# A change to a kernel

A Trainium2 kernel in raw Bass. Each change is traced through the code before it is run; then its result is given, and at the end why.

## The inputs

From the reference program:

~~~python
kernel_name = 'mk_conv_preact_d2_conv_nchw64_r2_44e20b'
~~~

The reference program's inputs, by name, type and shape:

~~~text
x: float32 [2, 32, 48, 48]
L0_conv_W1: float32 [16, 32]
L0_conv_b1: float32 [16]
L0_conv_a1: float32 [1]
L0_conv_W2: float32 [16, 32]
L0_conv_b2: float32 [16]
L0_conv_a2: float32 [1]
L0_conv_Wa: float32 [32, 32]
L0_conv_ba: float32 [32]
L0_conv_aa: float32 [1]
L0_conv_Wd: float32 [32, 32, 3, 3]
L0_conv_bd: float32 [32]
~~~

## The kernel

This version passes the check below. Parts that the changes do not touch are left out, as marked.

~~~python
from contextlib import ExitStack
import concourse.bass as bass
import concourse.mybir as mybir
import numpy as np
F32 = mybir.dt.float32
F32R = mybir.dt.float32r
ALU = mybir.AluOpType
ACT = mybir.ActivationFunctionType
AX = mybir.AxisListType
B, C, H, W = 2, 32, 48, 48
CR = C // 2
Q = H * W
HL, WL = H // 2, W // 2
L = HL * WL
HALF = L // 2
ROWS = 8
CHUNK = ROWS * W
NCH = Q // CHUNK
# ... lines 19 to 23 left out
TPC = 3
JW = W // TPC
NT = B * NCH * TPC
NG = B * NCH
# ... lines 28 to 30 left out
KP = WL + 1
PT = (HL + 2) * KP + 2
KROWS = 5
KB = 5
KEYS = [KROWS * KP] * 4 + [(HL - 4 * KROWS) * KP]
# ... lines 36 to 39 left out
COLS = 30
# ... lines 41 to 54 left out
BLOCKS = NCH + 2
TILE = ROWS * JW
SLOTS = TPC + 2
BLOCK = SLOTS * TILE
NEAR = 3
SHIFTS = [(0, 3), (-1, 3), (1, 2)]
IM2COL = len(SHIFTS) + 3
EMPTIES = {"mean": "dve", "bias_2": "dve", "bias_1": "dve", "bias_a": "dve", "conv2": "dve", "conv1": "dve", "emb": "dve", "ek": "act", "norm": "dve", "inorm": "dve", "zn": "act", "d1": "act",
           "d2": "dve"}
BEFORE = [
    ("xs", 0, (0,)), ("mean", 0, (0,)), ("weights", 0, (0,)), ("bias_2", 0, (0,)), ("conv2", 0, (0, 1)),
# ... lines 66 to 88 stand in the diff
    before = [(name, b, k) for name, b, parts in BEFORE for k in parts]
    starts = [(first + int(k * pace), name, b, k) for name, b, n, first, pace in SPREAD for k in range(n)]
    starts.sort(key=lambda job: job[0])
    gaps = {}
    for eng in ("pe", "act", "dve", "pool"):
        gaps[eng] = {}
# ... lines 95 to 103 stand in the diff
def sums_done(b, name, jb):
    return NSUMS * b + SUMS[name] + SUMS_EVERY[name] * jb + 1
def program(nc, x, params, dct, x1_copy, out):
    before, gaps, behind = side_jobs()
    steps = TPC * NG + BEGIN
    ordered = before + [job for s in range(steps) for n in range(3) for job in gaps["pe"].get((s, n), [])] + behind
# ... lines 110 to 116 left out
    def emptied(n):
        eng = emptier(plan[n])
        return eng, sum(emptier(job) == eng for job in plan[:n + 1])
    with ExitStack() as ctx:
        def sb(name, shape, dt=F32):
# ... lines 122 to 143 left out
        bias = sb("bias", [128, B, 3])
# ... lines 145 to 148 left out
        bd = sb("bd", [128, 2])
        bd6 = sb("bd6", [128, 1])
# ... lines 151 to 159 left out
        vh = sb("vh", [128, Q], F32R)
        vl = sb("vl", [128, Q], F32R)
        vr = sb("vr", [128, Q], F32R)
        v2 = sb("v2", [128, Q])
        wh = [sb(f"wh{b}", [128, L], F32R) for b in range(B)]
        wl = [sb(f"wl{b}", [128, L], F32R) for b in range(B)]
        wr = [sb(f"wr{b}", [128, L], F32R) for b in range(B)]
# ... lines 167 to 172 left out
        with ExitStack() as over:
# ... lines 174 to 180 left out
            mimg = tmp("mimg", [96, BLOCKS * BLOCK], F32R)
# ... lines 182 to 184 left out
            emb = tmp("emb", [128, HL * KP])
# ... lines 186 to 188 left out
        zn = sb("zn", [W, C, H])
        xr = [sb(f"xr{b}", [2 * H, C // 2 * W]) for b in range(B)]
        d1 = sb("d1", [2 * H, C // 2 * W])
# ... lines 192 to 201 left out
        s_vh = sems("match_high_in", NCH)
        s_vl = sems("match_low_in", NCH)
        s_vr = sems("match_ninth_in", NCH)
# ... lines 205 to 213 left out
        s_bd6 = sem("output_bias")
# ... lines 215 to 225 left out
        s_slant = sem("slanted")
        s_sign = sem("slope_signs")
        s_zero = sem("operands_zeroed")
        s_bd = sem("output_bias_in")
        s_apart = sems("odd_taps_zeroed")
# ... lines 231 to 236 left out
        s_xres = sems("x_plus_bias")
# ... lines 238 to 240 left out
        s_dup = sems("match_blocks_doubled")
        s_wimg = sems("ref_image")
# ... lines 243 to 245 left out
        s_sq = sems("squares")
        s_inv = sems("inverse_norms")
        s_wsc = sems("keys_scaled")
        s_whi = sems("keys_high")
        s_w = sems("keys_ready")
# ... lines 251 to 264 left out
        s_x1 = sems("x1_rows")
# ... lines 266 to 272 left out
        def F(ap):
            return ap.bitcast(F32)
# ... lines 275 to 280 left out
        def wait_emptied(eng, name, b, i):
            who, count = emptied(misc_no[name, b, i])
            eng.wait_ge(s_free[who], count)
        def group(eng, name, b, i):
            n = misc_no[name, b, i]
            eng.wait_ge(s_mf, n + 1)
# ... lines 287 to 300 stand in the diff
            eng.wait_ge(s_wim[B - 1], 16 * IM2COL)
        def perform(jobs, handlers):
            for name, b, i in jobs:
                if name in handlers:
                    handlers[name](b, i)
        def x1(b):
            return v2[x1_rows(b), :]
        def x1_rows(b):
            return slice(2 * C * b, 2 * C * b + C)
# ... lines 310 to 314 left out
        def keys_at(tile, row, n, shift=0):
            at = (row + 1) * KP + 1 + shift
            return nt[:, tile, at:at + n]
        def queries(src, t, jb):
            at = CHUNK * t + TILE * jb
            return src[:, at:at + TILE]
        def match_rows_at(slot, blk, row):
            return BLOCK * blk + TILE * slot + JW * row
# ... lines 323 to 332 left out
        def add_pair(eng, k, which):
            place, dr = place_of(k)
            at = (dr + 1) * KP + 1
            dst = nt[:, COLS + 2 * (k % 2) + which, :]
# ... lines 337 to 341 left out
        def store(eng, b, i, t):
            wait_emptied(eng, "d2", b, i)
            dst = out[b].rearrange("(g p t) k l -> g t k p l", g=2, t=2)
            eng.dma_start(dst[i, t], res[b][H * t:H * (t + 1), CHUNK * i:CHUNK * (i + 1)]
                          .rearrange("k (p l) -> k p l", l=W)).then_inc(s_out, 16)
        def copied_by_act(k, blk):
            return blk % 2 or k >= NG - LAG and blk == KB - 1
        def wait_copied(eng, m):
            k, blk = m // KB, m % KB
            early, late = min(k, NG - LAG), max(k - (NG - LAG), 0)
            if copied_by_act(k, blk):
                eng.wait_ge(s_ya, 2 * early + 3 * late + blk // 2 + 1)
            else:
                eng.wait_ge(s_yd, 3 * early + 2 * late + blk // 2 + 1)
        @block.sync
        def _(sp):
            def load_x(b, quarters):
                src = x[b].rearrange("c h w -> c (h w)")
                for r in quarters:
                    sp.dma_start(x4[b][C * r:C * (r + 1), :],
                                 src[:, QUARTER * r:QUARTER * (r + 1)]).then_inc(s_x4[b], 16)
            def im2col(image, at, row, size, full, last, cols, done):
                pitch = image.shape[1]
                for k, (dx, n) in enumerate(SHIFTS):
                    src = image[32 * k:32 * k + CR, at + dx:at + dx + size]
                    src = bass.AP(src.tensor, src.offset, [[pitch, CR], [row, n], [1, size]])
                    dst = full[3 * CR * k:3 * CR * k + n * CR, cols]
                    sp.dma_start(dst, src).then_inc(done, 16)
                at = at + 2 * row + SHIFTS[2][0]
                src = image[64:64 + CR, at:at + size]
                for n in range(3):
                    sp.dma_start(last[CR * n:CR * (n + 1), cols], src).then_inc(done, 16)
            def ref_patches(b):
                sp.wait_ge(s_const, 6)
                sp.wait_ge(s_wimg[b], 2)
# ... lines 377 to 394 stand in the diff
            def embedding(b):
                wait_emptied(sp, "emb", b, 1)
                if b:
                    sp.wait_ge(s_mf, misc_no["ek", b - 1, 1] + 1)
                for n in range(4):
                    size = HL // 4 * KP
                    for q in range(4):
                        sp.dma_start(emb[C * n:C * (n + 1), size * q:size * (q + 1)],
                                     emq[C * q:C * (q + 1), size * n:size * (n + 1)]).then_inc(s_emb[b], 16)
            def output_weights():
                sp.wait_ge(s_wdin, 1)
                for u in range(2):
                    for v in range(2):
                        for si in range(u + 1):
                            for sj in range(v + 1):
                                tap = 3 * (0 if si else u + 1) + (0 if sj else v + 1)
                                k, n = C * (2 * u + v), C * (2 * si + sj)
                                sp.dma_start(wdf[k:k + C, n:n + C],
                                             params[0:C, P_WD + C * tap:P_WD + C * (tap + 1)]).then_inc(s_wdin, 16)
            def row_after(b):
                for jb in range(TPC):
                    sp.wait_ge(s_pn, TPC * NCH * b + jb + 1)
                    if b:
                        sp.wait_ge(s_add, sums_done(b - 1, "z5", jb))
                    sp.dma_start(nt[0:128 - JW, DOWN0 + jb, :], nt[JW:128, P0 + jb, :]).then_inc(s_down0[jb], 16)
            def row_before(b):
                for jb in range(TPC):
                    sp.wait_ge(s_pn, TPC * (NCH * (b + 1) - 1) + jb + 1)
                    if b:
                        sp.wait_ge(s_add, sums_done(b - 1, "z0", jb))
                    sp.dma_start(nt[JW:128, UP5 + jb, :], nt[0:128 - JW, P5 + jb, :]).then_inc(s_up5[jb], 16)
            load_x(0, range(2))
            load_x(1, range(4))
            sp.dma_start(b1[:, :], bass.AP(params.tensor, params.offset + P_B1, [[0, 6], [NP, CR], [1, 2]])).then_inc(s_b1, 16)
            output_weights()
            for b in range(B):
                sp.dma_start(bd[x1_rows(b), :], params[64:64 + C, P_BD:P_BD + 2]).then_inc(s_bd, 16)
# ... lines 432 to 440 stand in the diff
            embedding(0)
            ref_patches(1)
            for t in range(3):
                match_patches(1, t)
            row_before(0)
            row_after(1)
            match_patches(1, 3)
            embedding(1)
            match_patches(1, 4)
            match_patches(1, 5)
# ... lines 451 to 457 stand in the diff
                pairs = x1_copy[b].rearrange("(p t) (h w) -> t h p w", t=2, w=W)
                for t in range(2):
                    dst = xr[b][H * t:H * (t + 1), :].rearrange("h (p w) -> h p w", w=W)
                    sp.dma_start(dst, pairs[t]).then_inc(s_xr[b], 16)
            for i in range(2):
                store(sp, 0, i, 0)
                store(sp, 0, i, 1)
            for i in range(2):
                store(sp, B - 1, i, 0)
            sp.wait_ge(s_out, 16 * 4 * B)
        @block.gpsimd
        def _(pool):
# ... lines 470 to 479 left out
            for blk, row in ((0, 0), (BLOCKS - 1, ROWS - 1)):
                at = match_rows_at(1, blk, row)
                link(pool.memset(F(strided(mimg[:, :], at, (TILE, TPC), (1, JW))), 0.0))
            link(pool.memset(F(strided(mimg[32:64, :], match_rows_at(0, 0, 0), (BLOCK, BLOCKS), (JW, ROWS))), 0.0))
            at = match_rows_at(TPC + 1, 0, 0) + JW - 1
            pool.memset(F(strided(mimg[64:96, :], at, (BLOCK, BLOCKS), (JW, ROWS))), 0.0).then_inc(s_const, 2)
# ... lines 486 to 493 left out
            def pooled(b, _):
                pool.wait_ge(s_x4[b], 16 * 4)
                v = x4[b][:, :].rearrange("p (i u j v) -> p i u j v", u=2, j=WL, v=2)
                if b:
                    pool.wait_ge(s_mf, misc_no["conv2", b - 1, 1] + 1)
# ... lines 499 to 501 left out
                pool.tensor_tensor(x2[:, :].rearrange("p (i j) -> p i j", j=WL), v[:, :, 0, :], v[:, :, 1, :],
                                   ALU.add).then_inc(s_x2[b], 1)
# ... lines 504 to 508 left out
            def mean(b, _):
                inverse_root(gm[b][:, :], mhalf[:, :], s_var[b], s_root[b])
            def squares(b, _):
                pool.wait_ge(s_const, 6)
                pool.wait_ge(s_wimg[b], 2)
                if b:
                    pool.wait_ge(s_mf, misc_no["norm", b - 1, 0] + 1)
                n = L + 2 * WL
                src = wimg[32:64, 0:n]
                pool.tensor_tensor(sq[32:64, 1:1 + n], src, src, ALU.mult).then_inc(s_sqp[b], 1)
# ... lines 519 to 521 left out
                pool.tensor_tensor(sv, sv, sq[0:96, 1 + 2 * WL:1 + 2 * WL + L], ALU.add).then_inc(s_sv[b], 1)
# ... lines 523 to 527 left out
            def inverse_norms(b, _):
                wait_emptied(pool, "norm", b, 0)
                pool.tensor_tensor(nrm[:, 6:12], nrm[:, 0:6], mhalf[0:96, 0:1].to_broadcast([96, 6]),
                                   ALU.pow).then_inc(s_inv[b], 1)
                pool.wait_ge(s_inv[b], 1)
            def pair(k, which):
                if k >= 2:
# ... lines 535 to 543 stand in the diff
                                   nt[:, one, (row1 + 1) * KP + 1:(row1 + 1) * KP + 1 + n],
                                   nt[:, other, (row2 + 1) * KP + 1:(row2 + 1) * KP + 1 + n],
                                   ALU.add).then_inc(s_add, 1)
                pool.wait_ge(s_add, sums_done(b, name, jb))
                if name in TURNED and jb and (b < B - 1 or name != "z5"):
                    pair(NCH * b + TURNED.index(name), jb - 1)
            def wrapped_sums(b, jb):
                for n in (2 * jb, 2 * jb + 1):
                    name, at = ("z5", "z0")[n // TPC], n % TPC
# ... lines 553 to 556 left out
                    else:
                        pool.wait_ge(s_up5[at], 16 * (b + 1))
                        total(b, "z0", at, PAIR0[b] + at, 0, PAIR0[b] + at, 0, UP5 + at, -1, HL)
            def row_sums(g, jb):
# ... lines 561 to 563 left out
                pool.wait_ge(s_pn, TPC * g + jb + 1)
                if t == 1:
                    total(b, "pair0", jb, PAIR0[b] + jb, -1, P0 + jb, -1, P1 + jb, 0, HL + 1)
                elif t == 2:
                    pool.wait_ge(s_down0[jb], 16 * (b + 1))
                    total(b, "z1", jb, P0 + jb, 0, PAIR0[b] + jb, -1, P2 + jb, 1, HL)
                elif t == 3:
                    if b and jb == 0:
                        pool.wait_ge(s_zt, KB * (NCH * (b - 1) + 5))
                        pool.memset(nt[:, P1:P5, 0:KP], 0.0).then_inc(s_edge, 1)
                        pool.wait_ge(s_edge, b)
                    total(b, "pair2", jb, P2 + jb, -1, P2 + jb, -1, P3 + jb, 0, HL + 1)
                    total(b, "z2", jb, P1 + jb, -1, P2 + jb, 0, P1 + jb, -1, HL)
                elif t == 4:
                    total(b, "z3", jb, P2 + jb, -1, P2 + jb, -1, P4 + jb, 1, HL)
                elif t == 5:
                    total(b, "pair4", jb, P4 + jb, -1, P4 + jb, -1, P5 + jb, 0, HL + 1)
                    total(b, "z4", jb, P3 + jb, -1, P4 + jb, 0, P3 + jb, -1, HL)
# ... lines 582 to 588 stand in the diff
            output_weights()
            pool.wait_ge(s_wd, 1)
            for s in range(steps):
                if s < NT:
                    row_sums(s // TPC, s % TPC)
                if s >= TPC * NCH and s // TPC % NCH == 0:
                    wrapped_sums(s // TPC // NCH - 1, s % TPC)
# ... lines 596 to 599 left out
        def _(pe):
# ... lines 601 to 613 left out
            def mean(b, _):
# ... lines 615 to 620 left out
            def bias_2(b, _):
# ... lines 622 to 624 left out
            def bias_1(b, _):
                pe.wait_ge(s_wb1[b], 1)
                o = misc("bias_1", b, 0)
                nc.tensor.matmul(o[0:96, 0:1], wb1[b][0:C, 0, :], gm[b][0:C, 0:1], start=True, stop=True).then_inc(s_mf, 1)
            def bias_a(b, _):
                pe.wait_ge(s_wsf[b], 1)
                o = misc("bias_a", b, 0)
                nc.tensor.matmul(o[:, 0:1], wsf[:, :], gm[b][0:C, 0:1], start=True, stop=True).then_inc(s_mf, 1)
            def conv2(b, i):
# ... lines 634 to 641 left out
            def conv1(b, i):
# ... lines 643 to 647 left out
            def embed(b, i):
# ... lines 649 to 656 left out
            def embed_turned(b, i):
# ... lines 658 to 660 left out
                for k, blk in enumerate(range(4) if i == 0 else range(4, 5)):
                    n, at = KEYS[blk], KROWS * KP * blk
# ... lines 663 to 665 left out
            def norm(b, _):
# ... lines 667 to 673 left out
            def inverse_norms(b, i):
                pe.wait_ge(s_inv[b], 1)
                o = misc("inorm", b, i)
                for n in range(3):
                    last = nc.tensor.matmul(o[:, 96 * n:96 * (n + 1)],
                                            nrm[:, 6 + 3 * i + n:7 + 3 * i + n].to_broadcast([96, 128]), ident[0:96, 0:96],
                                            start=True, stop=True)
                last.then_inc(s_mf, 1)
# ... lines 682 to 695 stand in the diff
                last.then_inc(s_sc, 1)
            def turn(k, blk):
                b = k // NCH
                n, r = KEYS[blk], KROWS * blk
                m = KB * k + blk
                if blk == 0:
                    if k < NG - 2:
                        pe.wait_ge(s_pair, 2 * (k + 1))
                    else:
                        pe.wait_ge(s_other, 2 * (k - NG + 3))
# ... lines 706 to 714 left out
                first, second = COLS + 2 * (k % 2), COLS + 2 * (k % 2) + 1
# ... lines 716 to 721 left out
            def values(k, blk):
                b, n = k // NCH, KEYS[blk]
                wait_copied(pe, KB * k + blk)
                if blk == 0:
                    if k % NCH == 0:
                        wait_emptied(pe, "ek", b, 1)
# ... lines 728 to 733 left out
            def x1_turned(b, i):
                part = x1_rows(b)
                pe.wait_ge(s_xd[b], i + 1)
                o = misc("zn", b, i)
                for k in range(16):
                    at = W * (16 * i + k)
                    last = nc.tensor.transpose(o[0:W, C * k:C * (k + 1)], xd[part, at:at + W], ident[part, part])
                last.then_inc(s_mf, 1)
            def cosine_w(b, i):
                pe.wait_ge(s_cos, 16)
                wait_emptied(pe, "zn", b, 2)
# ... lines 745 to 759 left out
            handlers = {"idle": identities, "mean": mean, "bias_2": bias_2, "bias_1": bias_1, "bias_a": bias_a, "conv2": conv2, "conv1": conv1,
# ... lines 761 to 809 left out
        def _(act):
            def zeros():
                act.wait_ge(s_const, 2)
                def zero(dst, done):
                    shape = list(dst.shape)
                    one = strided(ones[0:shape[0], :], 0, *[(0, n) for n in shape[1:]])
                    nc.scalar.activation(dst, one, ACT.Copy, scale=0.0).then_inc(done, 1)
                zero(nt[:, 0:COLS, 0:KP], s_tiles)
                zero(nt[:, 0:COLS, PT - KP - 2:], s_tiles)
                zero(strided(nt[:, 0, :], KP, (PT, DOWN0), (KP, HL)), s_tiles)
                for b in range(B):
                    zero(wr[b][:, :], s_zero)
                zero(vr[:, :], s_zero)
            def match_high(b, i):
# ... lines 824 to 830 stand in the diff
                    act.wait_ge(s_msp[b], i - 1)
                nc.scalar.activation(mhi[:, i % 2, :], mst[:, i % 2, :], ACT.Copy, scale=lows[0:96, 0:1]).then_inc(s_mhi[b], 1)
# ... lines 833 to 839 stand in the diff
                dims = (BLOCK, n), (JW, ROWS), (1, JW - 1)
                nc.scalar.activation(strided(mimg[64:96, :], match_rows_at(TPC + 1, first, 0), *dims),
                                     F(strided(mimg[64:96, :], match_rows_at(1, first, 0) + 1, *dims)),
                                     ACT.Copy).then_inc(s_after[b], 1)
            def ninth_taps(b, t):
# ... lines 845 to 856 stand in the diff
                wait_emptied(act, ("bias_1", "bias_2", "bias_a")[which], b, 0)
                if k >= 2:
                    wait_emptied(act, *convs[k - 2])
                nc.scalar.activation(slanted[0:rows, k % 2, :], o[0:rows, 0:HALF], ACT.Identity,
                                     bias=sbias[0:rows, b, which:which + 1],
                                     scale=par[0:rows, P_A1 + which:P_A1 + which + 1]).then_inc(s_slant, 1)
            def embed_turned(b, i):
                o = group(act, "ek", b, i)
                n, first, blocks = (KEYS[0], 0, 4) if i == 0 else (KEYS[4], 4, 1)
# ... lines 866 to 868 left out
            def squares(b, _):
# ... lines 870 to 876 left out
            def keys_high(b, i):
                if b == 0:
                    act.wait_ge(s_zero, 3)
                cols = slice(HALF * i, HALF * (i + 1))
                act.wait_ge(s_wsc[b], i + 1)
                nc.scalar.activation(wh[b][:, cols], wim[:, cols], ACT.Copy).then_inc(s_whi[b], 1)
                wait_emptied(act, "inorm", b, i)
                nc.scalar.activation(wr[b][0:48, cols], wim8[0:48, cols], ACT.Copy).then_inc(s_whi[b], 1)
            def exp(t):
                g, jb = t // TPC, t % TPC
# ... lines 887 to 889 left out
                if g >= NCH:
                    act.wait_ge(s_zt, KB * (g - NCH + 1))
                nc.scalar.activation(strided(nt[:, tile_of(g, jb), :], KP + 1, (KP * HL // 2, 2), (KP, HL // 2), (1, WL)),
                                     strided(scores_of(t)[:, 0, :], 0, (512, 2), (WL, HL // 2), (1, WL)), ACT.Exp,
                                     bias=negm[:, t % 2:t % 2 + 1], accum_out=psm[:, t % 2:t % 2 + 1]).then_inc(s_ex, 1)
# ... lines 895 to 899 left out
            def sums_copied(k, blk):
# ... lines 901 to 904 left out
                else:
                    act.wait_ge(s_mf, misc_no["norm", B - 1, 0] + 1)
                nc.scalar.activation(strided(yf[0:n, blk, :], 0, (1, TPC), (W, ROWS), (TPC, JW)), planes(sums_bank(m), n),
                                     ACT.Copy).then_inc(s_ya, 1)
            def x1_turned(b, i):
                if i == 0:
                    if b:
                        act.wait_ge(s_mf, misc_no["d1", b - 1, 1] + 1)
# ... lines 913 to 917 left out
            def x1_normalise(b, i):
# ... lines 919 to 923 left out
                rows, cols = x1_rows(b), slice(Q // 3 * i, Q // 3 * (i + 1))
                nc.scalar.activation(xd[rows, cols], x1(b)[:, cols], ACT.Identity, bias=mv2[rows, 2:3],
                                     scale=mv2[rows, 3:4]).then_inc(s_xd[b], 1)
            def cosine_w(b, i):
                if emptier(("d1", b, i)) != "act":
                    return
                o = group(act, "d1", b, i)
# ... lines 931 to 937 stand in the diff
                        "x1n": x1_normalise, "zn": x1_turned, "d1": cosine_w}
            for r in (2, 3):
                src = x[0].rearrange("c h w -> c (h w)")
                nc.scalar.dma_start(x4[0][C * r:C * (r + 1), :],
                                    src[:, QUARTER * r:QUARTER * (r + 1)]).then_inc(s_x4[0], 16)
            nc.scalar.dma_start(par[0:96, :], params[0:96, :]).then_inc(s_par, 16)
            nc.scalar.dma_start(par[96:128, 0:P_A1], params[0:C, 0:P_A1]).then_inc(s_par, 16)
# ... lines 945 to 969 left out
        def _(dve):
# ... lines 971 to 978 left out
            def statistics(b, _):
# ... lines 980 to 982 left out
                if b:
                    dve.wait_ge(s_mf, misc_no["mean", b - 1, 0] + 1)
                link(nc.vector.bn_aggr(mv[:, :], bnst[:, :, :]))
                nc.vector.scalar_tensor_tensor(out=mv[:, 1:2], in0=mv[:, 0:1], scalar=mv[:, 0:1], in1=mv[:, 1:2],
                                               op0=ALU.mult, op1=ALU.add).then_inc(s_stat[b], 1)
            def mean(b, _):
# ... lines 989 to 1013 left out
            def weights(b, _):
# ... lines 1015 to 1046 left out
            def edges(image, row, rows, ready):
                nc.vector.memset(strided(image[32:64, :], row, (row, rows)), 0.0).then_inc(ready, 1)
                nc.vector.memset(strided(image[64:96, :], 1, (row, rows)), 0.0).then_inc(ready, 1)
            def prelu(name, b, i, rows, which, dst):
# ... lines 1051 to 1054 left out
                nc.vector.scalar_tensor_tensor(out=dst, in0=o[0:rows, 0:HALF].rearrange("p (h w) -> p h w", w=w),
                                               scalar=bias[0:rows, b, which:which + 1],
                                               in1=slanted[0:rows, k % 2, :].rearrange("p (h w) -> p h w", w=w),
                                               op0=ALU.add, op1=ALU.max).then_inc(s_free["dve"], 1)
            def ref_image(b, i):
# ... lines 1060 to 1063 left out
                at = WL + 1 + HALF * i
                prelu("conv2", b, i, 96, 1, wimg[:, at:at + HALF].rearrange("p (h w) -> p h w", w=WL))
                if i == 1:
                    wait_emptied(dve, "conv2", b, 1)
                    edges(wimg[:, WL:], WL, HL, s_wimg[b])
            def match_rows(b, i):
                if i >= 2:
                    dve.wait_ge(s_msp[b], i - 1)
                elif b:
                    dve.wait_ge(s_msp[b - 1], ROWS - 1 + i)
                rows = mst[:, i % 2, :].rearrange("p (h w) -> p h w", w=W)
                prelu("conv1", b, i, 96, 0, rows)
            def match_image(b, i):
# ... lines 1077 to 1080 left out
                if b:
                    wait_emptied(dve, "conv1", b, i)
# ... lines 1083 to 1087 left out
                rows = mst[:, i % 2, :].rearrange("p (j t w) -> p j t w", j=TPC, w=JW)
                nc.vector.tensor_tensor(strided(mimg[:, :], match_rows_at(1, 1, i), (TILE, TPC), (BLOCK, HALF // W), (1, JW)),
                                        rows, high, ALU.subtract).then_inc(s_msp[b], 1)
                if i == ROWS - 1:
                    dve.wait_ge(s_msp[b], ROWS)
                    rows = (TILE, TPC), (1, TILE - JW)
                    nc.vector.tensor_copy(strided(mimg[:, :], match_rows_at(1, 0, 1), *rows),
# ... lines 1095 to 1104 stand in the diff
                                      F(strided(mimg[32:64, :], match_rows_at(TPC, first, 0), *dims))).then_inc(s_before[b], 1)
            def embed(b, i):
# ... lines 1107 to 1112 stand in the diff
            def keys_scaled(b, i):
                dve.wait_ge(s_wim[b], 16 * IM2COL)
                o = group(dve, "inorm", b, i)
                cols = slice(HALF * i, HALF * (i + 1))
                nc.vector.scalar_tensor_tensor(out=wim[:, cols], in0=wim[:, cols], scalar=kscale[:, :],
                                               in1=o[:, 0:HALF], op0=ALU.mult, op1=ALU.mult).then_inc(s_wsc[b], 1)
                nc.vector.scalar_tensor_tensor(out=wim8[0:48, cols], in0=wim8[0:48, cols], scalar=kscale[0:48, :],
                                               in1=o[0:48, 0:HALF], op0=ALU.mult, op1=ALU.mult).then_inc(s_free["dve"], 1)
            def keys_low(b, i):
                wait_emptied(dve, "inorm", b, i)
                dve.wait_ge(s_wsc[b], i + 1)
                dve.wait_ge(s_whi[b], 2 * (i + 1))
                cols = slice(HALF * i, HALF * (i + 1))
                link(nc.vector.tensor_tensor(wl[b][:, cols], wim[:, cols], F(wh[b][:, cols]), ALU.subtract))
                low = slice(2 * CR, 3 * CR)
                nc.vector.tensor_tensor(wr[b][low, cols], wim8[low, cols], F(wr[b][low, cols]),
                                        ALU.subtract).then_inc(s_w[b], 1)
# ... lines 1130 to 1137 left out
            def sums_copied(k, blk):
# ... lines 1139 to 1142 left out
                else:
                    dve.wait_ge(s_mf, misc_no["norm", B - 1, 0] + 1)
                nc.vector.tensor_copy(strided(yf[0:n, blk, :], 0, (1, TPC), (W, ROWS), (TPC, JW)),
                                      planes(sums_bank(m), n)).then_inc(s_yd, 1)
            def last_sum(at):
                b, n = B - 1, KP * HL - 1
                dve.wait_ge(s_add, sums_done(b, "z4", TPC - 1))
                dve.wait_ge(s_up5[at], 16 * B)
                dst = nt[:, PAIR0[b] + at, KP + 1:KP + 1 + n]
                nc.vector.tensor_tensor(dst, dst, nt[:, UP5 + at, 1:1 + n], ALU.add).then_inc(s_last, 1)
            def last_pair(k):
                dve.wait_ge(s_zt, KB * (k - 1))
                if k == NG - 2:
                    dve.wait_ge(s_add, sums_done(B - 1, "z5", TPC - 1))
                else:
                    dve.wait_ge(s_last, TPC)
                for which in range(2):
                    add_pair(nc.vector, k, which).then_inc(s_other, 1)
            def finish(k, si):
                b, t = k // NCH, ZT[k % NCH]
                if si == 0:
# ... lines 1164 to 1170 stand in the diff
                tap = strided(yt[2 * C * si:2 * C * (si + 1), k % 2, :], 0, (W, rows), (1, W))
                nc.vector.scalar_tensor_tensor(out=image, in0=tap, scalar=1.0 / 6.0, in1=image, op0=ALU.mult,
# ... lines 1173 to 1184 stand in the diff
            def x1_deviation(b, _):
                variance(x1_rows(b), bnst2, mv2, s_var2[b])
            def x1_centre(b, _):
                rows = x1_rows(b)
                dve.wait_ge(s_root2[b], 1)
                nc.vector.tensor_scalar(mv2[rows, 2:3], mv2[rows, 0:1], mv2[rows, 3:4], -1.0, ALU.mult,
                                        ALU.mult).then_inc(s_nb, 1)
            def x1_normalise(b, i):
# ... lines 1193 to 1197 left out
                rows, cols = x1_rows(b), slice(Q // 3 * i, Q // 3 * (i + 1))
                nc.vector.tensor_scalar(xd[rows, cols], x1(b)[:, cols], mv2[rows, 0:1], mv2[rows, 3:4], ALU.subtract,
                                        ALU.mult).then_inc(s_xd[b], 1)
            def cosine_w(b, i):
# ... lines 1202 to 1204 left out
                dve.wait_ge(s_mf, misc_no["d2", b - 1, 1] + 1)
                nc.vector.tensor_copy(d1[:, CHUNK * i:CHUNK * (i + 1)], o[0:2 * H, 0:CHUNK]).then_inc(s_free["dve"], 1)
            def result(b, i):
                if i == 0:
                    dve.wait_ge(s_xr[b], 16 * 2)
                o = group(dve, "d2", b, i)
                cols = slice(CHUNK * i, CHUNK * (i + 1))
                nc.vector.tensor_tensor(res[b][:, cols], o[0:2 * H, 0:CHUNK], xr[b][:, cols],
                                        ALU.add).then_inc(s_free["dve"], 1)
            handlers = {"xs": statistics, "mean": mean, "weights": weights, "wst": embed_weights,
# ... lines 1215 to 1228 stand in the diff
                if s + 1 == FILL:
                    inverse_sum(s)
                if s + 1 < NT:
                    maximum(s + 1)
                if s + 1 < FILL:
                    inverse_sum(s)
                perform(gaps["dve"].get((s, 0), []), handlers)
# ... lines 1236 to 1240 left out
                    inverse_sum(s + 1)
                if k >= 0 and j == 0:
                    sums_copied(k, 0)
                perform(gaps["dve"].get((s, 1), []), handlers)
                if k >= 0 and j == 1:
# ... lines 1246 to 1263 stand in the diff
            join_taps(B - 1, 2)
            x1_statistics(B - 1, 4)
            x1_statistics(B - 1, 5)
            perform(behind, handlers)
def kernel(**inputs):
# ... lines 1269 to 1275 left out
        rows = slice(32 * r, 32 * (r + 1))
# ... lines 1277 to 1296 left out
~~~

## The check

Each version is built for the chip and then run in the instruction-level simulator with its race detector on. The run must end, and the outputs must be finite and agree with the reference within bounds. A version can fail by a data race, a semaphore race, a deadlock, NaN or inf, wrong values, a read of memory that it has not written, or a refusal by the build. The simulator fills memory that was never written with NaN and refuses most reads of bytes that still belong to an earlier tile.

## Change 1, to the kernel above

~~~diff
--- before.py
+++ after.py
@@ -66,23 +66,22 @@
     ("squares", 0, (0,)), ("bias_1", 0, (0,)), ("conv1", 0, (0, 1)), ("match", 0, (0,)), ("xs", 1, (0,)),
     ("conv1", 0, (2,)), ("match", 0, (1,)), ("conv1", 0, (3,)), ("match", 0, (2,)), ("conv1", 0, (4,)), ("match", 0, (3,)),
     ("conv1", 0, (5,)), ("match", 0, (4,)), ("norm", 0, (0,)), ("conv1", 0, (6,)), ("match", 0, (5,)),
-    ("conv1", 0, (7,)), ("match", 0, (6, 7)), ("ninth", 0, (0, 1, 2)), ("inorm", 0, (0, 1)), ("keys", 0, (0, 1)),
-    ("mean", 1, (0,))]
+    ("conv1", 0, (7,)), ("match", 0, (6, 7)), ("inorm", 0, (0, 1)), ("mean", 1, (0,)), ("dup", 0, (0,)), ("keys", 0, (0, 1)),
+    ("after", 0, (0,)), ("ninth", 0, (0, 1)), ("weights", 1, (0,))]
 SPREAD = [
-    ("wst", 0, 1, 0, 1), ("bias_a", 0, 1, 1, 1), ("weights", 1, 1, 1, 1), ("emb", 0, 2, 2, 1), ("ninths", 0, 3, 4, 4),
-    ("bias_2", 1, 1, 4, 1), ("conv2", 1, 2, 5, 1), ("bias_1", 1, 1, 7, 1), ("squares", 1, 1, 8, 1),
-    ("conv1", 1, 8, 9, 3.5), ("match", 1, 8, 11, 3.5),
-    ("norm", 1, 1, 14, 1), ("ek", 0, 2, 28, 2), ("inorm", 1, 2, 25, 3.5), ("keys", 1, 2, 40, 3),
-    ("wst", 1, 1, 46, 1), ("bias_a", 1, 1, 47, 1), ("residual", 0, 1, 33, 1),
-    ("emb", 1, 2, 51, 3), ("ek", 1, 2, 80, 2), ("residual", 1, 1, 66, 1),
+    ("wst", 0, 1, 0, 1), ("bias_2", 1, 1, 0, 1), ("bias_1", 1, 1, 0, 1), ("conv2", 1, 2, 1, 1), ("bias_a", 0, 1, 2, 1),
+    ("emb", 0, 2, 4, 1), ("conv1", 1, 8, 7, 3), ("match", 1, 8, 7, 3), ("squares", 1, 1, 9, 1), ("dup", 1, 1, 29, 1),
+    ("after", 1, 1, 30, 1), ("norm", 1, 1, 20, 1), ("ek", 0, 2, 30, 1), ("residual", 0, 1, 36, 1), ("residual", 1, 1, 37, 1),
+    ("inorm", 1, 2, 42, 3), ("keys", 1, 2, 45, 3), ("wst", 1, 1, 57, 1), ("bias_a", 1, 1, 61, 1), ("emb", 1, 2, 65, 3),
+    ("ek", 1, 2, 85, 3),
     ("stats", 0, 6, 98, 1), ("deviation", 0, 1, 105, 1), ("centre", 0, 1, 119, 1), ("x1n", 0, 3, 121, 3)]
 CLASSES = [2, 3, 4, 5, 0, 1]
 NTAIL = 6
 BEHIND_PE = {
-    "act": {"conv2": 1, "conv1": 1, "emb": 1, "ek": 1, "zn": 1, "d1": 1, "match": 2},
-    "dve": {"mean": 2, "bias_2": 2, "bias_1": 2, "bias_a": 2, "conv2": 2, "conv1": 2, "emb": 2, "norm": 2,
-            "inorm": 2, "keys": 1, "match": 1, "d1": 2, "d2": 2},
-    "pool": {"mean": 3, "norm": 3, "squares": 1, "deviation": 1}}
+    "act": {"conv2": 1, "conv1": 1, "emb": 1, "ek": 1, "match": 7, "after": 5},
+    "dve": {"bias_2": 1, "bias_1": 1, "bias_a": 3, "conv2": 3, "conv1": 3, "emb": 3, "norm": 2, "inorm": 2, "keys": 2,
+            "match": 4, "dup": 4},
+    "pool": {"norm": 3, "squares": 1, "deviation": 1}}
 def stages(b, *names):
     return [(name, b, i) for name, n in names for i in range(n)]
 def side_jobs():
@@ -95,9 +94,9 @@
         for at, name, b, k in starts:
             at += BEHIND_PE.get(eng, {}).get(name, 0)
             gaps[eng].setdefault(divmod(at, 3), []).append((name, b, k))
-    behind = stages(1, ("deviation", 1)) + stages(0, ("zn", 3), ("d1", 2))
-    behind += stages(1, ("x1n", 3)) + stages(0, ("d2", 2)) + [("idle", 1, 8)] + stages(1, ("zn", 3)) + [("idle", 1, 4)]
-    behind += stages(1, ("d1", 2)) + [("idle", 1, 2)] + stages(1, ("d2", 2))
+    behind = stages(1, ("deviation", 1)) + stages(0, ("zn", 3)) + [("idle", 1, 3)] + stages(0, ("d1", 2))
+    behind += stages(1, ("x1n", 3)) + [("d2", 0, 0)] + stages(1, ("zn", 3)) + [("d2", 0, 1), ("idle", 1, 2)]
+    behind += stages(1, ("d1", 2), ("d2", 2))
     return before, gaps, behind
 def emptier(job):
     return "dve" if job == ("d1", B - 1, 1) else EMPTIES[job[0]]
@@ -287,14 +286,21 @@
             return bank(n)
         def strided(ap, start, *dims):
             return bass.AP(ap.tensor, ap.offset + start, [list(ap.ap[0])] + [list(d) for d in dims])
-        def ninth(eng, n, low, t):
-            at = match_rows_at(1 + SHIFTS[2][0], t + 2, 0)
-            return eng.dma_start(F(vr[CR * n:CR * (n + 1), CHUNK * t:CHUNK * (t + 1)]),
-                                 F(mimg[64 + low:64 + low + CR, at:at + CHUNK]))
+        def ninth(eng, n, low, t, many=1):
+            src = F(mimg[64 + low:64 + low + CR, :])
+            at = src.offset + match_rows_at(1 + SHIFTS[2][0], t + 2, 0)
+            return eng.dma_start(F(vr[CR * n:CR * (n + 1), CHUNK * t:CHUNK * (t + many)]),
+                                 bass.AP(src.tensor, at, [[mimg.shape[1], CR], [BLOCK, many], [1, CHUNK]]))
+        def arrived(eng, landed, g, images):
+            together = 16 * (3 if landed is s_vr else sum(n for _, n in SHIFTS))
+            if images == 1:
+                eng.wait_ge(landed[min(g, 1)], together if g else 48)
+            else:
+                eng.wait_ge(landed[g], (96, together + 48, 48)[min(g, 2)])
         def patches_in(eng, images):
-            for g in range(NCH):
-                for landed in (s_vh[g], s_vl[g], s_vr[g]):
-                    eng.wait_ge(landed, 48 * images)
+            for g in range(NCH if images > 1 else 2):
+                for landed in (s_vh, s_vl, s_vr):
+                    arrived(eng, landed, g, images)
         def place_free(eng):
             eng.wait_ge(s_mf, misc_no["ek", B - 1, 1] + 1)
             patches_in(eng, B)
@@ -377,18 +383,28 @@
                 if b:
                     sp.wait_ge(s_w[b - 1], 2)
                 im2col(wimg, 1, WL, L, wim, wim8, slice(0, L), s_wim[b])
-            def match_patches(b, t):
+            def match_patches(b, t, many=1):
                 part = 1 if t + 2 < NEAR else 2
                 sp.wait_ge(s_before[b], part)
                 sp.wait_ge(s_after[b], part)
                 if b:
                     sp.wait_ge(s_sc, TPC * (NCH * (b - 1) + t + 1))
                 pitch = mimg.shape[1]
+                cols = slice(CHUNK * t, CHUNK * (t + many))
                 for low, dst, done in ((0, vh, s_vh[t]), (CR, vl, s_vl[t])):
                     for k, (dx, n) in enumerate(SHIFTS):
                         src = F(mimg[32 * k + low:32 * k + low + CR, :])
-                        src = bass.AP(src.tensor, src.offset + match_rows_at(1 + dx, t, 0), [[pitch, CR], [BLOCK, n], [1, CHUNK]])
-                        sp.dma_start(F(dst[3 * CR * k:3 * CR * k + n * CR, CHUNK * t:CHUNK * (t + 1)]), src).then_inc(done, 16)
+                        at = src.offset + match_rows_at(1 + dx, t, 0)
+                        if many == 1:
+                            sp.dma_start(F(dst[3 * CR * k:3 * CR * k + n * CR, cols]),
+                                         bass.AP(src.tensor, at, [[pitch, CR], [BLOCK, n], [1, CHUNK]])).then_inc(done, 16)
+                        else:
+                            for row in range(n):
+                                to = F(dst[3 * CR * k + row:3 * CR * k + row + 1, cols])
+                                wide = dst.shape[1]
+                                to = bass.AP(to.tensor, to.offset, [[n * wide, CR], [1, CHUNK * many]])
+                                sp.dma_start(to, bass.AP(src.tensor, at + BLOCK * row,
+                                                         [[pitch, CR], [BLOCK, many], [1, CHUNK]])).then_inc(done, 16)
                 if b:
                     for n, low in enumerate((0, CR, 0)):
                         ninth(sp, n, low, t).then_inc(s_vr[t], 16)
@@ -432,9 +448,13 @@
             for b in range(B):
                 sp.dma_start(x1(b), x[b].rearrange("c h w -> c (h w)")).then_inc(s_xin[b], 16)
             sp.dma_start(cosm[:, :], dct).then_inc(s_cos, 16)
+            sp.wait_ge(s_zero, 3)
+            for b in range(B):
+                odd = v2[2 * C * b + C:2 * C * (b + 1), :]
+                sp.dma_start(odd, F(vr[128 - C:128, :])).then_inc(s_apart[b], 16)
             ref_patches(0)
-            for t in range(NCH):
-                match_patches(0, t)
+            match_patches(0, 0)
+            match_patches(0, 1, NCH - 1)
             sp.wait_ge(s_tiles, NTILE_EDGES)
             sp.wait_ge(s_blank, 1)
             row_after(0)
@@ -451,7 +471,7 @@
             for b in range(B):
                 if b:
                     row_before(b)
-                sp.wait_ge(s_x1[b], 3)
+                sp.wait_ge(s_x1[b], 6)
                 sp.dma_start(x1_copy[b], x1(b)).then_inc(s_x1out[b], 16)
                 sp.wait_ge(s_x1out[b], 16)
                 place_free(sp)
@@ -535,9 +555,6 @@
                     pool.wait_ge(s_zt, KB * (k - 1))
                 add_pair(nc.gpsimd, k, which).then_inc(s_pair, 1)
                 pool.wait_ge(s_pair, 2 * k + which + 1)
-            def odd_taps(b, _):
-                pool.memset(v2[2 * C * b + C:2 * C * (b + 1), :], 0.0).then_inc(s_apart[b], 1)
-                pool.wait_ge(s_apart[b], 1)
             def total(b, name, jb, dst, to, one, row1, other, row2, rows):
                 n = KP * rows - 1
                 pool.tensor_tensor(nt[:, dst, (to + 1) * KP + 1:(to + 1) * KP + 1 + n],
@@ -582,7 +599,7 @@
             def deviation(b, i):
                 rows = x1_rows(b)
                 inverse_root(mv2[rows, :], mhalf[rows, :], s_var2[b], s_root2[b])
-            handlers = {"xs": pooled, "mean": mean, "squares": squares, "norm": inverse_norms, "residual": odd_taps, "deviation": deviation}
+            handlers = {"xs": pooled, "mean": mean, "squares": squares, "norm": inverse_norms, "deviation": deviation}
             zeros()
             shifted_tiles()
             perform(before, handlers)
@@ -682,14 +699,16 @@
             def scores(t):
                 g, jb = t // TPC, t % TPC
                 b, i = g // NCH, g % NCH
-                if i == 0 and jb == 0:
-                    pe.wait_ge(s_w[b], 2)
                 if t > 1:
                     pe.wait_ge(s_ex, t - 1 if t < FILL else t)
-                passes = ((vh, wh, s_vh[i]), (vh, wl, s_vh[i]), (vl, wh, s_vl[i]), (vr, wr, s_vr[i]))
+                passes = ((vh, wh, s_vh), (vh, wl, s_vh), (vl, wh, s_vl), (vr, wr, s_vr))
                 for n, (m, w, landed) in enumerate(passes):
                     if jb == 0:
-                        pe.wait_ge(landed, 48 * (b + 1))
+                        arrived(pe, landed, i, b + 1)
+                        if i == 0 and n == 0:
+                            pe.wait_ge(s_whi[b], 3)
+                        if i == 0 and n == 1:
+                            pe.wait_ge(s_w[b], 2)
                     for h in range(2):
                         last = nc.tensor.matmul(scores_of(t)[:, h, 0:HALF], queries(m, i, jb), w[b][:, HALF * h:HALF * (h + 1)],
                                                 start=n == 0, stop=n == 3)
@@ -824,7 +843,6 @@
                 if b:
                     if i == ROWS - 1:
                         after(b, 1)
-                        after(b, 2)
                     return
                 wait_emptied(act, "conv1", b, i)
                 if i >= 2:
@@ -833,7 +851,6 @@
                 if i == ROWS - 1:
                     act.wait_ge(s_msp[b], ROWS)
                     after(b, 1)
-                    after(b, 2)
             def after(b, part):
                 act.wait_ge(s_dup[b], part)
                 first, n = ((0, NEAR), (NEAR, BLOCKS - NEAR))[part - 1]
@@ -845,12 +862,12 @@
                 act.wait_ge(s_zero, 3)
                 act.wait_ge(s_after[b], 1 if t + 2 < NEAR else 2)
                 for n, low in enumerate((0, CR, 0)):
-                    ninth(nc.scalar, n, low, t).then_inc(s_vr[t], 16)
+                    ninth(nc.scalar, n, low, t, NCH - 1 if t else 1).then_inc(s_vr[t], 16)
             def residual(b, _):
                 act.wait_ge(s_xin[b], 16)
                 act.wait_ge(s_bd6, b + 1)
-                part = x1_rows(b)
-                nc.scalar.activation(v2[part, :], v2[part, :], ACT.Identity, bias=bd6[part, 0:1]).then_inc(s_xres[b], 1)
+                first = strided(x1(b), 0, (W, H))
+                nc.scalar.activation(first, first, ACT.Identity, bias=bd6[x1_rows(b), 0:1]).then_inc(s_xres[b], 1)
             def slant(name, b, i, rows, which):
                 o = group(act, name, b, i)
                 k = convs.index((name, b, i))
@@ -931,7 +948,7 @@
                 if b:
                     act.wait_ge(s_mf, misc_no["d2", b - 1, 1] + 1)
                 nc.scalar.activation(d1[:, CHUNK * i:CHUNK * (i + 1)], o[0:2 * H, 0:CHUNK], ACT.Copy).then_inc(s_free["act"], 1)
-            handlers = {"match": match_high, "ninth": ninth_taps, "ninths": lambda b, i: ninth_taps(b, 3 + i), "residual": residual, "conv2": lambda b, i: slant("conv2", b, i, 96, 1),
+            handlers = {"match": match_high, "after": lambda b, i: after(b, 2), "ninth": ninth_taps, "residual": residual, "conv2": lambda b, i: slant("conv2", b, i, 96, 1),
                         "conv1": lambda b, i: slant("conv1", b, i, 96, 0),
                         "emb": lambda b, i: slant("emb", b, i, 128, 2),
                         "ek": embed_turned, "squares": squares, "keys": keys_high,
@@ -1095,10 +1112,12 @@
                                           F(strided(mimg[:, :], match_rows_at(1, NCH, 0), *rows))).then_inc(s_dup[b], 1)
                     dve.wait_ge(s_dup[b], 1)
                     columns_before(b, 0, NEAR)
-                    nc.vector.tensor_copy(strided(mimg[:, :], match_rows_at(1, BLOCKS - 1, 0), *rows),
-                                          F(strided(mimg[:, :], match_rows_at(1, 1, 1), *rows))).then_inc(s_dup[b], 1)
-                    dve.wait_ge(s_dup[b], 2)
-                    columns_before(b, NEAR, BLOCKS - NEAR)
+            def match_doubled(b, _):
+                rows = (TILE, TPC), (1, TILE - JW)
+                nc.vector.tensor_copy(strided(mimg[:, :], match_rows_at(1, BLOCKS - 1, 0), *rows),
+                                      F(strided(mimg[:, :], match_rows_at(1, 1, 1), *rows))).then_inc(s_dup[b], 1)
+                dve.wait_ge(s_dup[b], 2)
+                columns_before(b, NEAR, BLOCKS - NEAR)
             def columns_before(b, first, n):
                 dims = (BLOCK, n), (JW, ROWS), (1, JW - 1)
                 nc.vector.tensor_copy(strided(mimg[32:64, :], match_rows_at(0, first, 0) + 1, *dims),
@@ -1107,6 +1126,10 @@
                 if b and i == 0:
                     dve.wait_ge(s_emb[b - 1], 16 * 16)
                 prelu("emb", b, i, 128, 2, strided(emq[:, :], HL // 2 * KP * i, (KP, HL // 2), (1, WL)))
+            def output_bias(b, _):
+                dve.wait_ge(s_bd, 16 * B)
+                nc.vector.tensor_scalar_mul(bd6[x1_rows(b), :], bd[x1_rows(b), 0:1], 1.0 / 6.0).then_inc(s_bd6, 1)
+                dve.wait_ge(s_bd6, b + 1)
             def norms(b, _):
                 o = group(dve, "norm", b, 0)
                 nc.vector.tensor_scalar_max(nrm[:, 0:6], o[0:96, 0:6], NORM_EPS ** 2).then_inc(s_free["dve"], 1)
@@ -1164,7 +1187,7 @@
                     dve.wait_ge(s_mb, KB * (k + 1))
                     if k % NCH == 0:
                         dve.wait_ge(s_xres[b], 1)
-                        dve.wait_ge(s_apart[b], 1)
+                        dve.wait_ge(s_apart[b], 16)
                 rows = ROWS - 1 if si and t == NCH - 1 else ROWS
                 both = v2[2 * C * b:2 * C * (b + 1), :]
                 image = strided(both, W * (t + si), (W * NCH, rows), (1, W))
@@ -1173,12 +1196,14 @@
                                                op1=ALU.add).then_inc(s_fin, 1)
                 dve.wait_ge(s_fin, 2 * k + si + 1)
             def join_taps(b, part):
-                first, n = CLASSES[2 * part], 2
-                dims = (W * NCH, ROWS), (W, n), (1, W - 1)
-                even = strided(x1(b), W * first + 1, *dims)
-                odd = strided(v2[2 * C * b + C:2 * C * (b + 1), :], W * first, *dims)
-                nc.vector.tensor_tensor(even, even, odd, ALU.add).then_inc(s_x1[b], 1)
-                dve.wait_ge(s_x1[b], part + 1)
+                for n in range(2):
+                    t = CLASSES[2 * part + n]
+                    dims = (W * NCH, ROWS), (1, W - 1)
+                    even = strided(x1(b), W * t + 1, *dims)
+                    odd = strided(v2[2 * C * b + C:2 * C * (b + 1), :], W * t, *dims)
+                    nc.vector.scalar_tensor_tensor(out=even, in0=even, scalar=bd6[x1_rows(b), 0:1], in1=odd, op0=ALU.add,
+                                                   op1=ALU.add).then_inc(s_x1[b], 1)
+                    dve.wait_ge(s_x1[b], 2 * part + n + 1)
             def x1_statistics(b, i):
                 rows = strided(x1(b), W * CLASSES[i], (W * NCH, ROWS), (1, W))
                 link(nc.vector.bn_stats(bnst2[x1_rows(b), i, :], rows))
@@ -1215,14 +1240,11 @@
                         "bias_2": lambda b, i: biases("bias_2", b, 96, 1),
                         "bias_1": lambda b, i: biases("bias_1", b, 96, 0),
                         "bias_a": lambda b, i: biases("bias_a", b, 128, 2),
-                        "conv2": ref_image, "conv1": match_rows, "match": match_image, "emb": embed, "norm": norms,
+                        "conv2": ref_image, "conv1": match_rows, "match": match_image, "dup": match_doubled, "emb": embed, "norm": norms,
                         "inorm": keys_scaled, "keys": keys_low, "stats": x1_statistics, "deviation": x1_deviation,
-                        "centre": x1_centre, "x1n": x1_normalise, "d1": cosine_w, "d2": result}
+                        "residual": output_bias, "centre": x1_centre, "x1n": x1_normalise, "d1": cosine_w, "d2": result}
             constants()
             perform(before, handlers)
-            for b in range(B):
-                dve.wait_ge(s_bd, 16 * B)
-                nc.vector.tensor_scalar_mul(bd6[x1_rows(b), :], bd[x1_rows(b), 0:1], 1.0 / 6.0).then_inc(s_bd6, 1)
             maximum(0)
             for s in range(steps):
                 k, j = divmod(s - BEGIN, TPC)
@@ -1246,18 +1268,20 @@
                     sums_copied(k, 2)
                 if k >= 0 and j == 2 and not copied_by_act(k, KB - 1):
                     sums_copied(k, KB - 1)
+                if k == NG - 3 and j == 1:
+                    last_pair(NG - 2)
+                if k == NG - 3 and j == 2:
+                    last_sum(0)
+                if k == NG - 2 and j < 2:
+                    last_sum(j + 1)
+                if k == NG - 2 and j == 2:
+                    last_pair(NG - 1)
                 if k >= 1 and j == 2 and (k - 1) % NCH in (2, 4, 5):
                     b, part = (k - 1) // NCH, ((k - 1) % NCH - 1) // 2
                     join_taps(b, part)
                     if b == B - 1:
                         x1_statistics(b, 2 * part)
                         x1_statistics(b, 2 * part + 1)
-                if k == NG - 3 and j == 1:
-                    last_pair(NG - 2)
-                if k == NG - 2:
-                    last_sum(j)
-                if k == NG - 2 and j == 2:
-                    last_pair(NG - 1)
                 perform(gaps["dve"].get((s, 2), []), handlers)
             finish(NG - 1, 0)
             finish(NG - 1, 1)
~~~

### Trace

1. Hunks in order.
 - BEFORE/SPREAD/BEHIND_PE: job order; new jobs `dup` and `after`; `weights` 1 moves into BEFORE.
 - `behind`: tail order.
 - `ninth`, `arrived`, `patches_in`: wide DMAs and the counts of `s_vh`, `s_vl`, `s_vr`.
 - `match_patches`: `many`, with row-wise DMAs into `vh`, `vl`.
 - SP start: zeros copied from `vr[96:128]` into the odd rows of `v2`, `s_apart` by 16; `s_x1` wait becomes 6.
 - Pool: `odd_taps` removed.
 - PE `scores`: waits on `s_whi` and `s_w`.
 - ACT: `after(b, 2)` becomes a job; ninth is wide; `residual` covers column 0 only.
 - DVE: `match_doubled`, `output_bias`, `s_apart` 16, `join_taps` adds the bias per class; `last_sum` and `last_pair` move.

2. Emptying order. `emptied` counts in plan order, so DVE must empty in PE order. PE positions for DVE-emptied jobs: bias_2 0, bias_1 0, conv2 1 and 2, bias_a(0) 2, emb 4 and 5, conv1 7,10,...,28, norm 20, inorm 42 and 45, bias_a(1) 61, emb 65 and 68. DVE adds the offsets: 1, 1, 4, 5, 5, 7, 8, 10,...,31, norm 22, 44 and 47, 64, 68 and 71. Ties matter, among them these two: at 5, conv2_1 precedes bias_a; at 22, conv1_4 (start 19) precedes norm (start 20). Both keep the sorted list order, which is PE's. No count is swapped.

3. Slant buffers. ACT conv1 i sits at 8+3i and needs `convs[k-2]` emptied; for i≥2 DVE did that at 4+3i. For i=0 the need is emb_0 at DVE 7, for i=1 emb_1 at 8 against ACT 11. `mst` for image 1: conv1 i at 10+3i needs match i-2, at 5+3i. Ordered, with no cycle.

4. Wide patch geometry. BLOCK is 640, CHUNK 384, Q 2304. The old destination `3*CR*k : +n*CR` against source `[pitch,16],[640,n],[1,384]` put channel c, row r at partition 48k+n·c+r. The new destination starts at 48k+row and steps n·2304 for 16 channels: the same partitions. Last case k=2, n=2, row 1: 96+1+30 = 127. Source blocks are 1+row+m, at most 1+2+4 = 7, and columns 384..2303 are filled in order m. Partition movement is in dim 0 only, which the Trainium skill's DMA page demands. `ninth` with t=1, many=5 reads blocks 3..7, ending at 7·640+256+384 = 5120, exactly the row length.

5. Counts. `match_patches(0, 0)` gives 3 DMAs, 48. `match_patches(0, 1, 5)` gives 3+3+2 = 8 DMAs, 128 on `s_vh[1]` and on `s_vl[1]`; `ninth` gives 48. `arrived` with images 1 asks 48 at g=0, then 128 (or 48 for vr) on index 1. Image 2 adds 48 to each index: 96, 176 (96 for vr), 48 for g≥2. All are full totals.

6. Can group 5's wait of 128 on `s_vh[1]` be met by image 1's increments? `match_patches(1, 1)` waits `s_sc >= 6`, which follows PE's group 1, where 128 was already observed. The threshold is always crossed by image 0's eight DMAs. Later increments cannot supply a missing one, so this closes as no semaphore race.

7. Early start of patches 0. The first DMA reads blocks 0..2 after part 1. `match_doubled` writes block 7, and `columns_before(b, NEAR, 5)` and `after(b, 2)` write blocks 3..7. These are disjoint. The wide transfer waits for `s_before` and `s_after` at 2. For image 1, DVE match 7 is at 32, dup at 33, ACT match 7 at 35 and then `after` at 35 (start 28 before 30). Image 1's wait before rewriting `mimg` lies in lines left out.

8. `dup` in BEFORE follows inorm and mean(1). Does keys need it? `keys_scaled` waits `s_wim`, whose DMAs precede the match patches on SP, so there is no loop. ACT runs keys, after, ninth; DVE runs dup before keys. The order is acyclic.

9. Zeros by DMA. `s_zero >= 3` covers wr0, wr1 and vr. Ninth rows written later are 0..47, so 96..127 stay zero and written. Destinations are v2 32..63 and 96..127, while x1 loads 0..31 and 64..95. One DMA gives 16 per semaphore and `finish` waits 16. SP now blocks on ACT's zeros; ACT `keys_high` already waits for the same count, and BEFORE jobs ahead of it need no `wim` patch in the printed lines. The place of ACT's `zeros()` call is left out.

10. Key waits. `s_whi` runs wh half 0 (1), wr half 0 (2), wh half 1 (3). ACT is strict FIFO, so 3 covers both wh halves for pass 0. Pass 1 uses wl and waits `s_w >= 2`, as do the wr halves behind it. Image 1's keys end at DVE 50, step 16, which lies between `maximum(17)` and `maximum(18)`. PE `scores(18)` needs `s_ex >= 18`, that is exp(17). A cycle needs PE to place scores(18) in step 16 ahead of turns; that loop is left out.

11. Bias. `output_bias` writes bd6 after `s_bd` 32, and ACT waits `s_bd6 >= b+1`. Both sit at 36 and 37, step 12. ACT adds to column 0 (48 strided elements). `join_taps` starts at `W*t+1` for 47 columns and adds bd6 and odd. Six classes over parts 0..2 cover every row, each column biased once. `s_x1` reaches 6, which SP awaits. `finish` waits `s_xres`; with BEGIN unseen, `finish(0)` must follow step 12. ek(0) is placed at step 10, which makes that likely.

12. Join operands: even in quadrant 0 or 2, odd in 1 or 3. The Trainium skill's VectorE page warns that such an instruction can hang with a later one that has no wait between. Each is followed by `dve.wait_ge(s_x1[b], 2 * part + n + 1)`, which removes that exposure. The page also says the compiler back end refuses differing start partitions on both `tensor_tensor` and `scalar_tensor_tensor`; the opcode swap does not alter that status.

13. `last_sum(0)` moves to k=9, j=2. It writes `PAIR0`+0. DVE has already passed `last_pair(10)`, which waits for z5 jb 2, so Pool's sums are over. `s_up5[0]` 32 comes from SP's `row_before(1)`, behind `s_x1[0] >= 6`, joined at k=6. `last_pair(11)` still sees three `s_last`. No cycle.

14. Tail. d1(0) precedes zn(1), satisfying ACT's wait for d1(0,1); d2(0,1) precedes d1(1), satisfying the `d1` reuse. `weights` 1 now precedes `wst` 0; its body is left out, so a shared temporary cannot be excluded.

15. Weighing. No fault follows from the printed lines. The riskiest new access is the row-wise wide DMA into `vh`, closed by the stride `[n * wide, CR]` and the 128 in `arrived`. The remaining doubt is schedule placement (weights, ek, keys) against unseen loops. The forecast is a pass.

Verdict before the run: it passes the check (chance of passing: 77 in 100).

### Result

The version passed the check. It also gave the right result on a Trainium2 chip.

## Why change 1 passed

A near version failed with a data race:

~~~text
RaceCondition: Single-core race (core 0)
WRITE(wimg) without proper synchronization with prior op WRITE(wimg) which is DVE instruction #83, but this WRITE is only synchronized with DVE instructions through #82.
Prior Instruction I-2630 : DVE TensorScalarPtr wait:S[slanted]>=12 out=[dt.float32@wimg_set+313:[[626, 96], [1, 288]]] in=[dt.float32@pm_set:[[1024, 96], [1, 288]], dt.float32@bias_set+4:[[6, 96], [1, 1]], dt.float32@slanted_set+288:[[576, 96], [1, 288]]] op0=AluOpType.add reverse0=False op1=AluOpType.max reverse1=False apply_transpose=False is_tensor_scalar_addr=False is_scalar_tensor_tensor=True is_tensor_tensor_scan=False negate_second_output=False  update:S[misc_emptied_dve]++1
[cut]
~~~

From that version to this one (the hunks that bear on the fault; 6 others are left out):

~~~diff
--- before.py
+++ after.py
@@ -68,9 +68,9 @@
     ("conv1", 0, (5,)), ("match", 0, (4,)), ("norm", 0, (0,)), ("conv1", 0, (6,)), ("match", 0, (5,)),
     ("conv1", 0, (7,)), ("match", 0, (6, 7)), ("inorm", 0, (0, 1)), ("mean", 1, (0,)), ("dup", 0, (0,)), ("keys", 0, (0, 1)),
-    ("after", 0, (0,)), ("ninth", 0, (0, 1, 2)), ("weights", 1, (0,))]
+    ("after", 0, (0,)), ("ninth", 0, (0, 1)), ("weights", 1, (0,))]
 SPREAD = [
-    ("wst", 0, 1, 0, 1), ("bias_2", 1, 1, 0, 1), ("bias_1", 1, 1, 0, 1), ("conv2", 1, 2, 1, 1), ("bias_a", 0, 1, 3, 1),
-    ("emb", 0, 2, 6, 1), ("conv1", 1, 8, 4, 3), ("match", 1, 8, 4, 3), ("squares", 1, 1, 9, 1), ("dup", 1, 1, 26, 1),
-    ("after", 1, 1, 27, 1), ("norm", 1, 1, 20, 1), ("ek", 0, 2, 30, 1), ("residual", 0, 1, 36, 1), ("residual", 1, 1, 37, 1),
+    ("wst", 0, 1, 0, 1), ("bias_2", 1, 1, 0, 1), ("bias_1", 1, 1, 0, 1), ("conv2", 1, 2, 1, 1), ("bias_a", 0, 1, 2, 1),
+    ("emb", 0, 2, 4, 1), ("conv1", 1, 8, 7, 3), ("match", 1, 8, 7, 3), ("squares", 1, 1, 9, 1), ("dup", 1, 1, 29, 1),
+    ("after", 1, 1, 30, 1), ("norm", 1, 1, 20, 1), ("ek", 0, 2, 30, 1), ("residual", 0, 1, 36, 1), ("residual", 1, 1, 37, 1),
     ("inorm", 1, 2, 42, 3), ("keys", 1, 2, 45, 3), ("wst", 1, 1, 57, 1), ("bias_a", 1, 1, 61, 1), ("emb", 1, 2, 65, 3),
     ("ek", 1, 2, 85, 3),
@@ -80,5 +80,5 @@
 BEHIND_PE = {
     "act": {"conv2": 1, "conv1": 1, "emb": 1, "ek": 1, "match": 7, "after": 5},
-    "dve": {"bias_2": 1, "bias_1": 1, "bias_a": 1, "conv2": 3, "conv1": 3, "emb": 3, "norm": 2, "inorm": 2, "keys": 2,
+    "dve": {"bias_2": 1, "bias_1": 1, "bias_a": 3, "conv2": 3, "conv1": 3, "emb": 3, "norm": 2, "inorm": 2, "keys": 2,
             "match": 4, "dup": 4},
     "pool": {"norm": 3, "squares": 1, "deviation": 1}}
~~~

DVE-emptied banks are counted, not named: for a DVE-emptied job, `emptied(n)` returns how many DVE-emptied jobs `plan` holds up to and including it, and every such job increments the same `s_free["dve"]`. DVE must therefore empty in plan order.

In the near version the plan had image 1's conv2 at 1 and 2, then `bias_a` 0 at 3. DVE offsets 3 and 1 gave conv2 at 4 and 5 but `bias_a` at 4, so `bias_a` ran before conv2 part 1. Its increment met `wait_emptied(dve, "conv2", b, 1)` one job early, and the wait no longer covered the prelu write of `wimg`.

The message fits: output offset 313 is `WL + 1 + HALF`, `bias_set+4` is image 1 with `which` 1, and `slanted>=12` is the twelfth slant (2 + 8 + 2). That is conv2 part 1, #83, while the later write is synchronised only through #82. The other write is cut off; likely it is the first memset of `edges(wimg[:, WL:], WL, HL, s_wimg[b])`.

Here `("bias_a", 0, 1, 2, 1)` with `"bias_a": 3` lands at 5, level with conv2 part 1. The sort by start is stable and conv2 stands earlier in `SPREAD`, so both PE and DVE keep conv2 first. The counting rule comes from the code. That DVE's own order does not replace the wait follows from the message if the cut-off write is that memset, and the Trainium skill's VectorE page likewise denies same-engine safety for a read after a write.

The trace in hindsight. The forecast was right. Step 2 decided it: it compared plan order with DVE order and resolved the tie at 5, exactly where the near version swapped two jobs. It did not name the `edges` write which that count protects. Recounted, one clause is false as written: step 9 says that `BEFORE` jobs ahead of `keys_high` need no `wim` patch, but `("inorm", 0, (0, 1))` stands ahead of `keys` and its DVE half, `keys_scaled`, waits for `s_wim[b]`, as step 8 says; the clause holds only for ACT's own printed handlers. The other steps hold. Steps 3, 7, 9, 10, 11 and 14 leaned on left-out lines: the building of `convs`, image 1's wait before rewriting `mimg`, the call of `zeros()`, PE's loop, `BEGIN`, and the body of `weights`. Step 10's "needs `s_ex >= 18`" also assumes an unprinted `FILL` of at most 18. The pass shows that none of these schedule placements deadlocks or races in the simulator; the correct chip run adds that the output was right there.

To carry over. When jobs are rescheduled and a wait counts completions on one shared semaphore, list the jobs in the counting plan's order and in the incrementing engine's order, ties included, and check that they match. A swap makes a wait pass one job early, even between two writes on the same engine.
